# A change to a kernel

A Trainium2 kernel in Tile. Each change is traced through the code before it is run; then its result is given, and at the end why.

## The reference

~~~python
import numpy as np
import jax
import jax.numpy as jnp
def _softmax(x, axis=-1):
    return jax.nn.softmax(x, axis=axis)
def _gelu(x):
    return jax.nn.gelu(x, approximate=True)
def _silu(x):
    return jax.nn.silu(x)
def _sigmoid(x):
    return jax.nn.sigmoid(x)
def _layernorm(x, axis=-1, eps=1e-05):
    m = jnp.mean(x, axis=axis, keepdims=True)
    v = jnp.var(x, axis=axis, keepdims=True)
    return (x - m) / jnp.sqrt(v + eps)
def _scatter_add(tgt, idx, src, axis=0):
    return tgt.at[idx].add(src)
def _segment_sum(src, seg, n):
    return jax.ops.segment_sum(src, seg, n)
kernel_name = 'mk_macaron_d1_jaxref_r8_b32a26'
def setup_inputs(seed: int=0):
    np.random.seed(seed)
    _w = jnp.asarray
    def _L0_attn_setup():
        import jax, jax.numpy as jnp
        import numpy as np
        D_MODEL = 256
        N_HEADS = 16
        HEAD_DIM = D_MODEL // N_HEADS
        ROPE_THETA = 10000.0
        BATCH = 2
        SEQ_LEN = 256
        def _apply_rope(x):
            S = x.shape[2]
            inv_freq = 1.0 / ROPE_THETA ** (jnp.arange(0, HEAD_DIM, 2, dtype=jnp.float32) / HEAD_DIM)
            t = jnp.arange(S, dtype=jnp.float32)
            freqs = jnp.outer(t, inv_freq)
            cos = jnp.cos(freqs)
            sin = jnp.sin(freqs)
            x1 = x[..., 0::2]
            x2 = x[..., 1::2]
            rot = jnp.stack([x1 * cos - x2 * sin, x1 * sin + x2 * cos], axis=-1)
            return rot.reshape(x.shape)
        key = jax.random.key(seed)
        ks = jax.random.split(key, 5)
        scale = 1.0 / np.sqrt(D_MODEL)
        x = jax.random.normal(ks[0], (BATCH, SEQ_LEN, D_MODEL), dtype=jnp.float32)
        Wq = jax.random.normal(ks[1], (D_MODEL, D_MODEL), dtype=jnp.float32) * scale
        Wk = jax.random.normal(ks[2], (D_MODEL, D_MODEL), dtype=jnp.float32) * scale
        Wv = jax.random.normal(ks[3], (D_MODEL, D_MODEL), dtype=jnp.float32) * scale
        Wo = jax.random.normal(ks[4], (D_MODEL, D_MODEL), dtype=jnp.float32) * scale
        return {'x': x, 'Wq': Wq, 'Wk': Wk, 'Wv': Wv, 'Wo': Wo}
    _L0_attn_in = _L0_attn_setup()
    def _L0_ffn_setup():
        import jax, jax.numpy as jnp
        import numpy as np
        EPS = 1e-08
        def _bit_quant(w):
            scale = jnp.maximum(jnp.mean(jnp.abs(w)), EPS)
            w_ternary = jnp.clip(jnp.round(w / scale), -1.0, 1.0)
            return w + jax.lax.stop_gradient(w_ternary - w)
        key = jax.random.key(seed)
        k = jax.random.split(key, 5)
        emb, dff = (256, 1024)
        B, S = (4, 256)
        x = jax.random.normal(k[0], (B, S, emb), dtype=jnp.float32)
        w1 = jax.random.normal(k[1], (dff, emb), dtype=jnp.float32) * 0.02
        b1 = jax.random.normal(k[2], (dff,), dtype=jnp.float32) * 0.02
        w2 = jax.random.normal(k[3], (emb, dff), dtype=jnp.float32) * 0.02
        b2 = jax.random.normal(k[4], (emb,), dtype=jnp.float32) * 0.02
        return {'x': x, 'w1': w1, 'b1': b1, 'w2': w2, 'b2': b2}
    _L0_ffn_in = _L0_ffn_setup()
    _d = {'L0_attn_x': _L0_attn_in['x'], 'L0_attn_Wq': _L0_attn_in['Wq'], 'L0_attn_Wk': _L0_attn_in['Wk'], 'L0_attn_Wv': _L0_attn_in['Wv'], 'L0_attn_Wo': _L0_attn_in['Wo'], 'L0_ffn_w1': _L0_ffn_in['w1'], 'L0_ffn_b1': _L0_ffn_in['b1'], 'L0_ffn_w2': _L0_ffn_in['w2'], 'L0_ffn_b2': _L0_ffn_in['b2']}
    _x0 = _d['L0_attn_x']
    _d['L0_attn_x'] = jax.random.normal(jax.random.fold_in(jax.random.key(seed), 1), (16, 256, 256), dtype=_x0.dtype)
    del _x0
    return _d
def reference(L0_attn_x, L0_attn_Wq, L0_attn_Wk, L0_attn_Wv, L0_attn_Wo, L0_ffn_w1, L0_ffn_b1, L0_ffn_w2, L0_ffn_b2):
    def _L0_attn_ref(x, Wq, Wk, Wv, Wo):
        import jax, jax.numpy as jnp
        import numpy as np
        D_MODEL = 256
        N_HEADS = 16
        HEAD_DIM = D_MODEL // N_HEADS
        ROPE_THETA = 10000.0
        BATCH = 2
        SEQ_LEN = 256
        def _apply_rope(x):
            S = x.shape[2]
            inv_freq = 1.0 / ROPE_THETA ** (jnp.arange(0, HEAD_DIM, 2, dtype=jnp.float32) / HEAD_DIM)
            t = jnp.arange(S, dtype=jnp.float32)
            freqs = jnp.outer(t, inv_freq)
            cos = jnp.cos(freqs)
            sin = jnp.sin(freqs)
            x1 = x[..., 0::2]
            x2 = x[..., 1::2]
            rot = jnp.stack([x1 * cos - x2 * sin, x1 * sin + x2 * cos], axis=-1)
            return rot.reshape(x.shape)
        B, S, _ = x.shape
        q = (x @ Wq.T).reshape(B, S, N_HEADS, HEAD_DIM).transpose(0, 2, 1, 3)
        k = (x @ Wk.T).reshape(B, S, N_HEADS, HEAD_DIM).transpose(0, 2, 1, 3)
        v = (x @ Wv.T).reshape(B, S, N_HEADS, HEAD_DIM).transpose(0, 2, 1, 3)
        q = _apply_rope(q)
        k = _apply_rope(k)
        scores = jnp.einsum('bhqd,bhkd->bhqk', q, k) / np.sqrt(HEAD_DIM).astype(np.float32)
        causal = jnp.tril(jnp.ones((S, S), dtype=bool))
        scores = jnp.where(causal, scores, -jnp.inf)
        attn = jax.nn.softmax(scores, axis=-1)
        out = jnp.einsum('bhqk,bhkd->bhqd', attn, v)
        out = out.transpose(0, 2, 1, 3).reshape(B, S, N_HEADS * HEAD_DIM)
        return out @ Wo.T
    def _L0_ffn_ref(x, w1, b1, w2, b2):
        import jax, jax.numpy as jnp
        import numpy as np
        EPS = 1e-08
        def _bit_quant(w):
            scale = jnp.maximum(jnp.mean(jnp.abs(w)), EPS)
            w_ternary = jnp.clip(jnp.round(w / scale), -1.0, 1.0)
            return w + jax.lax.stop_gradient(w_ternary - w)
        w1q = _bit_quant(w1)
        w2q = _bit_quant(w2)
        h = jnp.einsum('bsd,fd->bsf', x, w1q) + b1
        h = jax.nn.gelu(h, approximate=False)
        return jnp.einsum('bsf,df->bsd', h, w2q) + b2
    x = L0_attn_x
    x = x + 0.5 * _L0_ffn_ref(_layernorm(x, axis=-1), L0_ffn_w1, L0_ffn_b1, L0_ffn_w2, L0_ffn_b2)
    x = x + _L0_attn_ref(_layernorm(x, axis=-1), L0_attn_Wq, L0_attn_Wk, L0_attn_Wv, L0_attn_Wo)
    x = x + 0.5 * _L0_ffn_ref(_layernorm(x, axis=-1), L0_ffn_w1, L0_ffn_b1, L0_ffn_w2, L0_ffn_b2)
    return x
_drawn_inputs = setup_inputs
def setup_inputs(seed=0):
    import zlib
    import numpy as np
    out = dict(_drawn_inputs(seed))
    spreads = {}
    factors = {'L0_attn_Wq': 8.0,
     'L0_attn_Wk': 8.0,
     'L0_attn_Wv': 8.0,
     'L0_attn_Wo': 8.0,
     'L0_ffn_b1': 8.0,
     'L0_ffn_b2': 200.0}
    for name, (base, spread) in spreads.items():
        noise = np.random.default_rng([zlib.crc32(name.encode()), seed]).standard_normal(out[name].shape)
        drawn = base * np.exp(spread * noise) if base else spread * noise
        out[name] = jnp.asarray(drawn.astype(out[name].dtype))
    for name, factor in factors.items():
        out[name] = (out[name] * factor).astype(out[name].dtype)
    return out
~~~

## The kernel

This version passes the check below.

~~~python
from contextlib import ExitStack
import concourse.bass as bass
import concourse.tile as tile
from concourse import mybir
from concourse.masks import make_causal_mask, make_identity
from concourse._compat import with_exitstack
FP = mybir.dt.float32
AF = mybir.ActivationFunctionType
ALU = mybir.AluOpType
AX = mybir.AxisListType
PSUM = bass.MemoryType.PSUM
P = 128
D = 256
KC = D // P
FF = 1024
NFC = FF // P
H = 16
HD = D // H
S = 256
LN_EPS = 1e-5
QUANT_EPS = 1e-8
MASKED = -1e30
@with_exitstack
def kernel_body(
    ctx: ExitStack,
    tc: tile.TileContext,
    x: bass.AP,
    wqkvT: bass.AP,
    woT: bass.AP,
    w1T: bass.AP,
    b1T: bass.AP,
    w2T: bass.AP,
    b2: bass.AP,
    rope_c: bass.AP,
    rope_s: bass.AP,
    out: bass.AP,
):
    nc = tc.nc
    NT = x.shape[0]
    NB = NT // S
    NTILE = NT // P
    BT = 4
    TB = BT * P
    NBLK = NT // TB
    const = ctx.enter_context(tc.tile_pool(name="const", bufs=1))
    state = ctx.enter_context(tc.tile_pool(name="state", bufs=1))
    w1q = const.tile([P, KC, FF], FP, name="w1q")
    w2q = const.tile([P, NFC, D], FP, name="w2q")
    wqkv = const.tile([P, KC, 3 * D], FP, name="wqkv")
    wo = const.tile([P, KC, D], FP, name="wo")
    b1_sb = const.tile([P, NFC], FP, name="b1_sb")
    b2_sb = const.tile([P, D], FP, name="b2_sb")
    cos_sb = const.tile([P, 2, HD], FP, name="cos_sb")
    sin_sb = const.tile([P, 2, HD], FP, name="sin_sb")
    xs = [state.tile([P, BT, D], FP, name=f"x_{i}") for i in range(NBLK)]
    nc.sync.dma_start(out=w1q, in_=w1T.rearrange("(k p) f -> p k f", p=P))
    nc.scalar.dma_start(out=w2q, in_=w2T.rearrange("(k p) d -> p k d", p=P))
    for i in range(NBLK):
        nc.sync.dma_start(
            out=xs[i],
            in_=x[i * TB : (i + 1) * TB, :].rearrange("(n p) d -> p n d", p=P),
        )
    nc.scalar.dma_start(out=b1_sb, in_=b1T)
    nc.scalar.dma_start(out=b2_sb, in_=b2.to_broadcast([P, D]))
    nc.scalar.dma_start(out=wqkv, in_=wqkvT.rearrange("(k p) f -> p k f", p=P))
    nc.scalar.dma_start(out=wo, in_=woT.rearrange("(k p) f -> p k f", p=P))
    nc.scalar.dma_start(out=cos_sb, in_=rope_c.rearrange("(c p) d -> p c d", p=P))
    nc.scalar.dma_start(out=sin_sb, in_=rope_s.rearrange("(c p) d -> p c d", p=P))
    ident = const.tile([P, P], FP, name="ident")
    make_identity(nc, ident)
    averaging = const.tile([P, P], FP, name="averaging")
    nc.gpsimd.memset(averaging, 1.0 / (D * FF))
    eps_sb = const.tile([P, 1], FP, name="eps_sb")
    nc.gpsimd.memset(eps_sb, LN_EPS)
    mask_q = const.tile([P, P], FP, name="mask_q")
    make_causal_mask(nc, mask_q, mask_val=MASKED)
    mask_k = const.tile([P, P], FP, name="mask_k")
    nc.gpsimd.memset(mask_k, 0.0)
    nc.gpsimd.affine_select(
        out=mask_k,
        in_=mask_k,
        compare_op=ALU.is_ge,
        fill=MASKED,
        base=0,
        pattern=[[1, P]],
        channel_multiplier=-1,
    )
    strips = [state.tile([P, 2, 2 * H, 32], FP, name=f"strips_{i}") for i in range(2)]
    vals = [state.tile([P, 2, H, P], FP, name=f"vals_{i}") for i in range(3)]
    def head_columns(t, c, base, n):
        at = t[:, c, :, :]
        return bass.AP(
            tensor=at.tensor, offset=at.offset + base, ap=[at.ap[0], [1024, 2], [144, n], [1, HD]]
        )
    for i in range(2):
        nc.gpsimd.memset(strips[i], 0.0)
        nc.gpsimd.memset(strips[i][:, :, H:, HD : HD + 1], 1.0)
    for v in vals:
        nc.gpsimd.memset(v, 0.0)
        for c in range(2):
            nc.gpsimd.memset(head_columns(v, c, 64, 4), 1.0)
            nc.gpsimd.memset(head_columns(v, c, 512, 4), 1.0)
    mv = [state.tile([P, NTILE, 2], FP, name=f"mv_{i}") for i in range(3)]
    rstd = [state.tile([P, NTILE], FP, name=f"rstd_{i}") for i in range(3)]
    small = ctx.enter_context(tc.tile_pool(name="small", bufs=4))
    def tokens(n):
        return xs[n // BT][:, n % BT, :]
    def stats(ln, n):
        st = small.tile([P, 6], FP, name="st")
        nc.vector.bn_stats(st, tokens(n))
        nc.vector.bn_aggr(mv[ln][:, n, :], st)
    def finish_stats(ln):
        sd = small.tile([P, NTILE], FP, name="sd")
        nc.scalar.activation(sd, mv[ln][:, :, 1], AF.Sqrt, bias=eps_sb)
        nc.vector.reciprocal(rstd[ln], sd)
    def normalize(ln, n, to):
        nc.vector.tensor_scalar(
            to,
            tokens(n),
            mv[ln][:, n, 0:1],
            rstd[ln][:, n : n + 1],
            ALU.subtract,
            ALU.mult,
        )
    with tc.tile_pool(name="quant", bufs=2) as qp, tc.tile_pool(
        name="quant_ps", bufs=2, space=PSUM
    ) as qps:
        for w in (w1q, w2q):
            flat = w.rearrange("p a b -> p (a b)")
            total = small.tile([P, 1], FP, name="total")
            nc.vector.tensor_reduce(total, flat, AX.X, ALU.add, apply_absolute_value=True)
            mean = qps.tile([P, 1], FP, name="mean")
            nc.tensor.matmul(mean, averaging, total, start=True, stop=True)
            half = small.tile([P, 2], FP, name="half")
            nc.vector.tensor_scalar(half[:, 0:1], mean, QUANT_EPS, 0.5, ALU.max, ALU.mult)
            nc.vector.tensor_scalar(half[:, 1:2], mean, QUANT_EPS, -0.5, ALU.max, ALU.mult)
            above = qp.tile([P, KC * FF], FP, name="above")
            nc.vector.tensor_scalar(above, flat, half[:, 0:1], None, ALU.is_gt)
            minus = qp.tile([P, KC * FF], FP, name="minus")
            nc.vector.scalar_tensor_tensor(
                minus, flat, half[:, 1:2], above, ALU.is_lt, ALU.subtract
            )
            nc.vector.tensor_add(minus, minus, flat)
            nc.vector.tensor_sub(flat, flat, minus)
        for n in range(NTILE):
            stats(0, n)
        finish_stats(0)
    def ffn(ln, after):
        with tc.tile_pool(name=f"ffn{ln}", bufs=2) as pool, tc.tile_pool(
            name=f"ffn{ln}_tp", bufs=2, space=PSUM
        ) as ps_t, tc.tile_pool(name=f"ffn{ln}_h", bufs=4, space=PSUM) as ps_h, tc.tile_pool(
            name=f"ffn{ln}_y", bufs=2, space=PSUM
        ) as ps_y:
            def prepare(i):
                xn = pool.tile([P, BT, D], FP, name="xn")
                for t in range(BT):
                    normalize(ln, i * BT + t, xn[:, t, :])
                xnT = pool.tile([P, KC, TB], FP, name="xnT")
                for k in range(KC):
                    tp = ps_t.tile([P, TB], FP, name="tp")
                    for t in range(BT):
                        nc.tensor.transpose(
                            tp[:, t * P : (t + 1) * P], xn[:, t, k * P : (k + 1) * P], ident
                        )
                    nc.vector.tensor_copy(xnT[:, k, :], tp)
                return xnT
            def up(i, xnT):
                hT = pool.tile([P, NFC, TB], FP, name="hT")
                for f in range(NFC):
                    h = ps_h.tile([P, TB], FP, name="h")
                    for k in range(KC):
                        nc.tensor.matmul(
                            h,
                            w1q[:, k, f * P : (f + 1) * P],
                            xnT[:, k, :],
                            start=(k == 0),
                            stop=(k == KC - 1),
                        )
                    nc.scalar.activation(hT[:, f, :], h, AF.Gelu, bias=b1_sb[:, f : f + 1])
                return hT
            def down(i, hT):
                for t in range(BT):
                    y = ps_y.tile([P, D], FP, name="y")
                    for f in range(NFC):
                        nc.tensor.matmul(
                            y,
                            hT[:, f, t * P : (t + 1) * P],
                            w2q[:, f, :],
                            start=(f == 0),
                            stop=(f == NFC - 1),
                        )
                    yb = pool.tile([P, D], FP, name="yb")
                    nc.vector.tensor_add(yb, y, b2_sb)
                    xt = xs[i][:, t, :]
                    nc.vector.scalar_tensor_tensor(xt, yb, 0.5, xt, ALU.mult, ALU.add)
                    after(i, t)
            xnT = prepare(0)
            waiting = None
            for i in range(NBLK):
                hT = up(i, xnT)
                if i + 1 < NBLK:
                    xnT = prepare(i + 1)
                if waiting is not None:
                    down(*waiting)
                waiting = (i, hT)
            down(*waiting)
    ffn(0, lambda i, t: stats(1, i * BT + t))
    finish_stats(1)
    with tc.tile_pool(name="proj", bufs=2) as pp, tc.tile_pool(
        name="heads", bufs=2
    ) as hp, tc.tile_pool(name="probs", bufs=3) as prp, tc.tile_pool(
        name="ps_sc", bufs=2, space=PSUM
    ) as ps_sc, tc.tile_pool(name="ps_av", bufs=2, space=PSUM) as ps_av, tc.tile_pool(
        name="ps_mm", bufs=2, space=PSUM
    ) as ps_mm:
        qT, kT, mT, oT, av = {}, {}, {}, {}, {}
        def project(b):
            xn = pp.tile([P, 2, D], FP, name="xn_a")
            for c in range(2):
                normalize(1, 2 * b + c, xn[:, c, :])
            tp = ps_mm.tile([P, KC, S], FP, name="mm")
            for k in range(KC):
                for c in range(2):
                    nc.tensor.transpose(
                        tp[:, k, c * P : (c + 1) * P], xn[:, c, k * P : (k + 1) * P], ident
                    )
            xnT = pp.tile([P, KC, S], FP, name="xnT_a")
            nc.scalar.copy(xnT, tp)
            for c in range(2):
                qk = ps_mm.tile([P, 2 * H, HD], FP, name="mm")
                v = ps_mm.tile([P, 2, 8, HD], FP, name="mm")
                for to, cols in ((qk, slice(0, 2 * D)), (v, slice(2 * D, 3 * D))):
                    for k in range(KC):
                        nc.tensor.matmul(
                            to,
                            xnT[:, k, c * P : (c + 1) * P],
                            wqkv[:, k, cols],
                            start=(k == 0),
                            stop=(k == KC - 1),
                        )
                t1 = pp.tile([P, 2 * H, HD], FP, name="t1")
                t2 = pp.tile([P, 2 * H, HD], FP, name="t2")
                cos = cos_sb[:, c, :].unsqueeze(1)
                sin = sin_sb[:, c, :].unsqueeze(1)
                nc.vector.tensor_mul(t1, qk, cos.to_broadcast([P, 2 * H, HD]))
                for o in range(2):
                    nc.vector.tensor_mul(
                        t2[:, :, o::2],
                        qk[:, :, 1 - o :: 2],
                        sin[:, :, o::2].to_broadcast([P, 2 * H, HD // 2]),
                    )
                nc.gpsimd.tensor_add(strips[b % 2][:, c, :, 0:HD], t1, t2)
                nc.scalar.copy(head_columns(vals[b % 3], c, 0, 8), v)
        def turn(b, to, first, groups):
            tp = ps_mm.tile([P, 2, S], FP, name="mm")
            for n, g in enumerate(groups):
                for c in range(2):
                    h = first + 4 * g
                    nc.tensor.transpose(
                        tp[:, n, c * P : (c + 1) * P],
                        strips[b % 2][:, c, h : h + 4, :].rearrange("p h d -> p (h d)"),
                        ident,
                    )
            nc.scalar.copy(to[:, groups[0] : groups[-1] + 1, :], tp)
        def turn_all(b):
            qT[b] = hp.tile([P, 4, S], FP, name="qT")
            kT[b] = hp.tile([P, 4, S], FP, name="kT", bufs=3)
            for groups in ((0, 1), (2, 3)):
                turn(b, qT[b], 0, groups)
                turn(b, kT[b], H, groups)
        def turn_max(b, half):
            if half == 0:
                mT[b] = hp.tile([P, 4, S], FP, name="mT")
            turn(b, mT[b], 0, (2 * half, 2 * half + 1))
        def diagonals(sc):
            return sc.rearrange("p h (d w) -> p h d w", w=2 * P)[:, :, :, 0:P]
        def mask_diagonals(sc, mask):
            nc.vector.tensor_add(
                diagonals(sc),
                diagonals(sc),
                mask.unsqueeze(1).unsqueeze(1).to_broadcast([P, 2, 2, P]),
            )
        def maxima(b, p):
            sc = ps_sc.tile([P, 2, 512], FP, name="sc")
            for j in range(2):
                h = 2 * p + j
                rows, g = slice(32 * (h % 4), 32 * (h % 4) + HD), h // 4
                for c in range(2):
                    nc.tensor.matmul(
                        sc[:, j, c * P : c * P + (c + 1) * P],
                        qT[b][rows, g, c * P : (c + 1) * P],
                        kT[b][rows, g, 0 : (c + 1) * P],
                        start=True,
                        stop=True,
                    )
            mask_diagonals(sc, mask_q)
            for c in range(2):
                nc.vector.tensor_reduce(
                    strips[b % 2][:, c, 2 * p : 2 * p + 2, HD],
                    sc[:, :, c * P : c * P + (c + 1) * P],
                    AX.X,
                    ALU.max,
                    negate=True,
                )
        def weights(b, p):
            sc = ps_sc.tile([P, 2, 512], FP, name="sc")
            for j in range(2):
                h = 2 * p + j
                rows, g = slice(32 * (h % 4), 32 * (h % 4) + HD + 1), h // 4
                for c in range(2):
                    nc.tensor.matmul(
                        sc[:, j, c * S : S + c * P],
                        kT[b][rows, g, c * P : (c + 1) * P],
                        mT[b][rows, g, c * P : S],
                        start=True,
                        stop=True,
                    )
            mask_diagonals(sc, mask_k)
            pT = prp.tile([P, 2, S + P], FP, name="pT")
            nc.scalar.activation(pT, sc[:, :, 0 : S + P], AF.Exp, scale=HD**-0.5)
            return pT
        def attend(b, p, pT):
            if p % 2 == 0:
                av[b] = ps_av.tile([P, S], FP, name="av")
            for j in range(2):
                for c in range(2):
                    nc.tensor.matmul(
                        av[b][:, c * P : S],
                        vals[b % 3][:, c, 2 * p + j, :],
                        pT[:, j, c * S : S + c * P],
                        start=(p % 2 == 0 and j == 0 and c == 0),
                        stop=(p % 2 == 1 and j == 1 and c == 1),
                    )
            if p % 2 == 1:
                g = p // 2
                if g == 0:
                    oT[b] = pp.tile([P, KC, S], FP, name="oT")
                own = slice(64 * (g % 2), 64 * (g % 2) + 64)
                other = slice(64 - 64 * (g % 2), 128 - 64 * (g % 2))
                inv = pp.tile([P, S], FP, name="inv")
                nc.vector.reciprocal(inv[own, :], av[b][other, :])
                nc.vector.tensor_mul(oT[b][own, g // 2, :], av[b][own, :], inv[own, :])
        def project_out(b):
            y = ps_mm.tile([P, 2, D], FP, name="mm")
            for c in range(2):
                for k in range(KC):
                    nc.tensor.matmul(
                        y[:, c, :],
                        oT[b][:, k, c * P : (c + 1) * P],
                        wo[:, k, :],
                        start=(k == 0),
                        stop=(k == KC - 1),
                    )
            at = 2 * b % BT
            xt = xs[2 * b // BT][:, at : at + 2, :]
            nc.vector.tensor_add(xt, y, xt)
            for c in range(2):
                stats(2, 2 * b + c)
        NP = H // 2
        project(0)
        turn_all(0)
        waiting = None
        for b in range(NB + 1):
            for p in range(NP):
                pT = weights(b - 1, p) if b > 0 else None
                if b < NB:
                    maxima(b, p)
                if waiting is not None:
                    attend(*waiting)
                waiting = (b - 1, p, pT) if b > 0 else None
                if p == 1 and b > 0:
                    turn_max(b - 1, 1)
                if p == 2:
                    if b > 1:
                        project_out(b - 2)
                    if b + 1 < NB:
                        project(b + 1)
                if p == 5:
                    if b + 1 < NB:
                        turn_all(b + 1)
                    if b < NB:
                        turn_max(b, 0)
        attend(*waiting)
        project_out(NB - 1)
    finish_stats(2)
    def store(i, t):
        if t == BT - 1:
            nc.sync.dma_start(
                out=out[i * TB : (i + 1) * TB, :].rearrange("(n p) d -> p n d", p=P),
                in_=xs[i],
            )
    ffn(2, store)
def _rope_tables():
    import numpy as np
    inv_freq = (
        1.0 / np.float32(10000.0) ** (np.arange(0, HD, 2, dtype=np.float32) / np.float32(HD))
    ).astype(np.float32)
    freqs = np.outer(np.arange(S, dtype=np.float32), inv_freq).astype(np.float32)
    cos, sin = np.cos(freqs), np.sin(freqs)
    c = np.stack([cos, cos], axis=-1).reshape(S, HD)
    s = np.stack([-sin, sin], axis=-1).reshape(S, HD)
    return np.ascontiguousarray(c, np.float32), np.ascontiguousarray(s, np.float32)
def kernel(**inputs):
    import numpy as np
    import concourse.bacc as bacc
    from concourse.bass_utils import run_bass_kernel_spmd
    a = {name: np.asarray(v) for name, v in inputs.items()}
    x = a["L0_attn_x"]
    rope_c, rope_s = _rope_tables()
    arrays = {
        "x": x.reshape(-1, D),
        "wqkvT": np.concatenate(
            [a["L0_attn_Wq"].T, a["L0_attn_Wk"].T, a["L0_attn_Wv"].T], axis=1
        ),
        "woT": a["L0_attn_Wo"].T,
        "w1T": a["L0_ffn_w1"].T,
        "b1T": a["L0_ffn_b1"].reshape(NFC, P).T,
        "w2T": a["L0_ffn_w2"].T,
        "b2": a["L0_ffn_b2"].reshape(1, D),
        "rope_c": rope_c,
        "rope_s": rope_s,
    }
    arrays = {f"in_{name}_dram": np.ascontiguousarray(v) for name, v in arrays.items()}
    nc = bacc.Bacc("TRN2", target_bir_lowering=False, num_devices=1)
    args = [
        nc.dram_tensor(name, v.shape, mybir.dt.from_np(v.dtype), kind="ExternalInput").ap()
        for name, v in arrays.items()
    ]
    args.append(nc.dram_tensor("out_0_dram", (x.shape[0] * S, D), FP, kind="ExternalOutput").ap())
    with tile.TileContext(nc) as tc:
        kernel_body(tc, *args)
    r = run_bass_kernel_spmd(nc, [arrays], core_ids=[0])
    return r.results[0]["out_0_dram"].reshape(x.shape)
~~~

## The check

Each version is built for the chip and then run in the instruction-level simulator with its race detector on. The run must end, and the outputs must be finite and agree with the reference within bounds. A version can fail by a data race, a semaphore race, a deadlock, NaN or inf, wrong values, a read of memory that it has not written, or a refusal by the build. The simulator fills memory that was never written with NaN and refuses most reads of bytes that still belong to an earlier tile. Tile gives a tile its slot at its first write; tiles of one tag take their slots in the order in which the code first writes them, while other ready work may be reordered; a deadlock over slots is found when the kernel is built.

## Change 1, to the kernel above

~~~diff
--- before.py
+++ after.py
@@ -5,6 +5,7 @@
 from concourse.masks import make_causal_mask, make_identity
 from concourse._compat import with_exitstack
 FP = mybir.dt.float32
+FR = mybir.dt.float32r
 AF = mybir.ActivationFunctionType
 ALU = mybir.AluOpType
 AX = mybir.AxisListType
@@ -70,36 +71,23 @@
     make_identity(nc, ident)
     averaging = const.tile([P, P], FP, name="averaging")
     nc.gpsimd.memset(averaging, 1.0 / (D * FF))
-    eps_sb = const.tile([P, 1], FP, name="eps_sb")
-    nc.gpsimd.memset(eps_sb, LN_EPS)
     mask_q = const.tile([P, P], FP, name="mask_q")
     make_causal_mask(nc, mask_q, mask_val=MASKED)
-    mask_k = const.tile([P, P], FP, name="mask_k")
-    nc.gpsimd.memset(mask_k, 0.0)
-    nc.gpsimd.affine_select(
-        out=mask_k,
-        in_=mask_k,
-        compare_op=ALU.is_ge,
-        fill=MASKED,
-        base=0,
-        pattern=[[1, P]],
-        channel_multiplier=-1,
-    )
+    mask_r = const.tile([P, 2, P], FR, name="mask_r")
+    for i in range(2):
+        nc.vector.tensor_copy(mask_r[:, i, :], mask_q)
+    ident_r = const.tile([P, P], FR, name="ident_r")
+    nc.vector.tensor_copy(ident_r, ident)
+    power = const.tile([P, BT], FP, name="power")
+    nc.gpsimd.memset(power, -0.5)
     strips = [state.tile([P, 2, 2 * H, 32], FP, name=f"strips_{i}") for i in range(2)]
-    vals = [state.tile([P, 2, H, P], FP, name=f"vals_{i}") for i in range(3)]
-    def head_columns(t, c, base, n):
-        at = t[:, c, :, :]
-        return bass.AP(
-            tensor=at.tensor, offset=at.offset + base, ap=[at.ap[0], [1024, 2], [144, n], [1, HD]]
-        )
+    vals = [state.tile([P, 2, H, 32], FP, name=f"vals_{i}") for i in range(4)]
     for i in range(2):
         nc.gpsimd.memset(strips[i], 0.0)
         nc.gpsimd.memset(strips[i][:, :, H:, HD : HD + 1], 1.0)
     for v in vals:
         nc.gpsimd.memset(v, 0.0)
-        for c in range(2):
-            nc.gpsimd.memset(head_columns(v, c, 64, 4), 1.0)
-            nc.gpsimd.memset(head_columns(v, c, 512, 4), 1.0)
+        nc.gpsimd.memset(v[:, :, :, HD : HD + 1], 1.0)
     mv = [state.tile([P, NTILE, 2], FP, name=f"mv_{i}") for i in range(3)]
     rstd = [state.tile([P, NTILE], FP, name=f"rstd_{i}") for i in range(3)]
     small = ctx.enter_context(tc.tile_pool(name="small", bufs=4))
@@ -109,10 +97,14 @@
         st = small.tile([P, 6], FP, name="st")
         nc.vector.bn_stats(st, tokens(n))
         nc.vector.bn_aggr(mv[ln][:, n, :], st)
-    def finish_stats(ln):
-        sd = small.tile([P, NTILE], FP, name="sd")
-        nc.scalar.activation(sd, mv[ln][:, :, 1], AF.Sqrt, bias=eps_sb)
-        nc.vector.reciprocal(rstd[ln], sd)
+    def finish_stats(ln, first, n):
+        var = small.tile([P, BT], FP, name="var")
+        nc.gpsimd.tensor_scalar(
+            var[:, 0:n], mv[ln][:, first : first + n, 1], LN_EPS, 1.0, ALU.add, ALU.mult
+        )
+        nc.gpsimd.tensor_tensor(
+            rstd[ln][:, first : first + n], var[:, 0:n], power[:, 0:n], ALU.pow
+        )
     def normalize(ln, n, to):
         nc.vector.tensor_scalar(
             to,
@@ -142,9 +134,6 @@
             )
             nc.vector.tensor_add(minus, minus, flat)
             nc.vector.tensor_sub(flat, flat, minus)
-        for n in range(NTILE):
-            stats(0, n)
-        finish_stats(0)
     def ffn(ln, after):
         with tc.tile_pool(name=f"ffn{ln}", bufs=2) as pool, tc.tile_pool(
             name=f"ffn{ln}_tp", bufs=2, space=PSUM
@@ -152,6 +141,10 @@
             name=f"ffn{ln}_y", bufs=2, space=PSUM
         ) as ps_y:
             def prepare(i):
+                if ln == 0:
+                    for t in range(BT):
+                        stats(0, i * BT + t)
+                    finish_stats(0, i * BT, BT)
                 xn = pool.tile([P, BT, D], FP, name="xn")
                 for t in range(BT):
                     normalize(ln, i * BT + t, xn[:, t, :])
@@ -204,17 +197,21 @@
                     down(*waiting)
                 waiting = (i, hT)
             down(*waiting)
-    ffn(0, lambda i, t: stats(1, i * BT + t))
-    finish_stats(1)
+    def after_first(i, t):
+        stats(1, i * BT + t)
+        if t == BT - 1:
+            finish_stats(1, i * BT, BT)
+    ffn(0, after_first)
     with tc.tile_pool(name="proj", bufs=2) as pp, tc.tile_pool(
         name="heads", bufs=2
-    ) as hp, tc.tile_pool(name="probs", bufs=3) as prp, tc.tile_pool(
+    ) as hp, tc.tile_pool(name="probs", bufs=4) as prp, tc.tile_pool(
         name="ps_sc", bufs=2, space=PSUM
-    ) as ps_sc, tc.tile_pool(name="ps_av", bufs=2, space=PSUM) as ps_av, tc.tile_pool(
-        name="ps_mm", bufs=2, space=PSUM
+    ) as ps_sc, tc.tile_pool(name="ps_av", bufs=1, space=PSUM) as ps_av, tc.tile_pool(
+        name="ps_mm", bufs=3, space=PSUM
     ) as ps_mm:
-        qT, kT, mT, oT, av = {}, {}, {}, {}, {}
-        def project(b):
+        xnT, qT, kT, mT, av, o, oT = {}, {}, {}, {}, {}, {}, {}
+        pT = {}
+        def turn_x(b):
             xn = pp.tile([P, 2, D], FP, name="xn_a")
             for c in range(2):
                 normalize(1, 2 * b + c, xn[:, c, :])
@@ -224,33 +221,33 @@
                     nc.tensor.transpose(
                         tp[:, k, c * P : (c + 1) * P], xn[:, c, k * P : (k + 1) * P], ident
                     )
-            xnT = pp.tile([P, KC, S], FP, name="xnT_a")
-            nc.scalar.copy(xnT, tp)
-            for c in range(2):
-                qk = ps_mm.tile([P, 2 * H, HD], FP, name="mm")
-                v = ps_mm.tile([P, 2, 8, HD], FP, name="mm")
-                for to, cols in ((qk, slice(0, 2 * D)), (v, slice(2 * D, 3 * D))):
-                    for k in range(KC):
-                        nc.tensor.matmul(
-                            to,
-                            xnT[:, k, c * P : (c + 1) * P],
-                            wqkv[:, k, cols],
-                            start=(k == 0),
-                            stop=(k == KC - 1),
-                        )
-                t1 = pp.tile([P, 2 * H, HD], FP, name="t1")
-                t2 = pp.tile([P, 2 * H, HD], FP, name="t2")
-                cos = cos_sb[:, c, :].unsqueeze(1)
-                sin = sin_sb[:, c, :].unsqueeze(1)
-                nc.vector.tensor_mul(t1, qk, cos.to_broadcast([P, 2 * H, HD]))
-                for o in range(2):
-                    nc.vector.tensor_mul(
-                        t2[:, :, o::2],
-                        qk[:, :, 1 - o :: 2],
-                        sin[:, :, o::2].to_broadcast([P, 2 * H, HD // 2]),
-                    )
-                nc.gpsimd.tensor_add(strips[b % 2][:, c, :, 0:HD], t1, t2)
-                nc.scalar.copy(head_columns(vals[b % 3], c, 0, 8), v)
+            xnT[b] = pp.tile([P, KC, S], FP, name="xnT_a")
+            nc.scalar.copy(xnT[b], tp)
+        def project(b, c):
+            qk = ps_mm.tile([P, 2 * H, HD], FP, name="mm")
+            v = ps_mm.tile([P, H, HD], FP, name="mm")
+            for to, cols in ((qk, slice(0, 2 * D)), (v, slice(2 * D, 3 * D))):
+                for k in range(KC):
+                    nc.tensor.matmul(
+                        to,
+                        xnT[b][:, k, c * P : (c + 1) * P],
+                        wqkv[:, k, cols],
+                        start=(k == 0),
+                        stop=(k == KC - 1),
+                    )
+            t1 = pp.tile([P, 2 * H, HD], FP, name="t1")
+            t2 = pp.tile([P, 2 * H, HD], FP, name="t2")
+            cos = cos_sb[:, c, :].unsqueeze(1)
+            sin = sin_sb[:, c, :].unsqueeze(1)
+            nc.vector.tensor_mul(t1, qk, cos.to_broadcast([P, 2 * H, HD]))
+            for i in range(2):
+                nc.vector.tensor_mul(
+                    t2[:, :, i::2],
+                    qk[:, :, 1 - i :: 2],
+                    sin[:, :, i::2].to_broadcast([P, 2 * H, HD // 2]),
+                )
+            nc.gpsimd.tensor_add(strips[b % 2][:, c, :, 0:HD], t1, t2)
+            nc.scalar.copy(vals[b % 4][:, c, :, 0:HD], v)
         def turn(b, to, first, groups):
             tp = ps_mm.tile([P, 2, S], FP, name="mm")
             for n, g in enumerate(groups):
@@ -262,84 +259,117 @@
                         ident,
                     )
             nc.scalar.copy(to[:, groups[0] : groups[-1] + 1, :], tp)
-        def turn_all(b):
-            qT[b] = hp.tile([P, 4, S], FP, name="qT")
-            kT[b] = hp.tile([P, 4, S], FP, name="kT", bufs=3)
-            for groups in ((0, 1), (2, 3)):
-                turn(b, qT[b], 0, groups)
-                turn(b, kT[b], H, groups)
+        def turn_qk(b, half):
+            if half == 0:
+                qT[b] = hp.tile([P, 4, S], FP, name="qT")
+                kT[b] = hp.tile([P, 4, S], FP, name="kT", bufs=3)
+            groups = (2 * half, 2 * half + 1)
+            turn(b, qT[b], 0, groups)
+            turn(b, kT[b], H, groups)
         def turn_max(b, half):
             if half == 0:
                 mT[b] = hp.tile([P, 4, S], FP, name="mT")
             turn(b, mT[b], 0, (2 * half, 2 * half + 1))
-        def diagonals(sc):
-            return sc.rearrange("p h (d w) -> p h d w", w=2 * P)[:, :, :, 0:P]
-        def mask_diagonals(sc, mask):
-            nc.vector.tensor_add(
-                diagonals(sc),
-                diagonals(sc),
-                mask.unsqueeze(1).unsqueeze(1).to_broadcast([P, 2, 2, P]),
+        def diagonals(t):
+            return t.rearrange("p h (d w) -> p h d w", w=2 * P)[:, :, :, 0:P]
+        def scores(bw, pw, bm, pm):
+            w = ps_sc.tile([P, 2, 512], FP, name="sc_w", bufs=1) if bw is not None else None
+            m = ps_sc.tile([P, 2, 512], FP, name="sc_m", bufs=1) if bm is not None else None
+            for c in range(2):
+                for j in range(2):
+                    if w is not None:
+                        h = 2 * pw + j
+                        rows, g = slice(32 * (h % 4), 32 * (h % 4) + HD + 1), h // 4
+                        nc.tensor.matmul(
+                            w[:, j, c * S : S + c * P],
+                            kT[bw][rows, g, c * P : (c + 1) * P],
+                            mT[bw][rows, g, c * P : S],
+                            start=(c == 0),
+                            stop=(c == 1),
+                        )
+                    if m is not None:
+                        h = 2 * pm + j
+                        rows, g = slice(32 * (h % 4), 32 * (h % 4) + HD), h // 4
+                        nc.tensor.matmul(
+                            m[:, j, c * P : c * P + (c + 1) * P],
+                            qT[bm][rows, g, c * P : (c + 1) * P],
+                            kT[bm][rows, g, 0 : (c + 1) * P],
+                            start=(c == 0),
+                            stop=False,
+                        )
+            if m is not None:
+                for j in range(2):
+                    nc.tensor.matmul(
+                        diagonals(m)[:, j, :, :], ident_r, mask_r, start=False, stop=True
+                    )
+                for c in range(2):
+                    nc.vector.tensor_reduce(
+                        strips[bm % 2][:, c, 2 * pm : 2 * pm + 2, HD],
+                        m[:, :, c * P : c * P + (c + 1) * P],
+                        AX.X,
+                        ALU.max,
+                        negate=True,
+                    )
+            if w is not None:
+                t = prp.tile([P, 2, 512], FP, name="pT")
+                nc.scalar.activation(
+                    t[:, :, 0 : S + P], w[:, :, 0 : S + P], AF.Exp, scale=HD**-0.5
+                )
+                nc.gpsimd.affine_select(
+                    out=diagonals(t),
+                    in_=diagonals(t),
+                    compare_op=ALU.is_ge,
+                    fill=0.0,
+                    base=0,
+                    pattern=[[0, 2], [0, 2], [1, P]],
+                    channel_multiplier=-1,
+                )
+                pT[bw, pw] = t
+        def attend(b, g):
+            if g % 2 == 0:
+                av[b] = ps_av.tile([P, 2, S], FP, name="av")
+            for c in range(2):
+                for r in range(4):
+                    nc.tensor.matmul(
+                        av[b][32 * r : 32 * r + 32, g % 2, c * P : S],
+                        vals[b % 4][:, c, 4 * g + r, :],
+                        pT[b, 2 * g + r // 2][:, r % 2, c * S : S + c * P],
+                        start=(c == 0),
+                        stop=(c == 1),
+                    )
+            if g % 2 == 1:
+                avs = pp.tile([P, 2, S], FP, name="avs")
+                nc.scalar.copy(avs, av[b])
+                av[b] = avs
+        def divide(b, half):
+            if half == 0:
+                o[b] = pp.tile([P, 2, H, HD], FP, name="o")
+            tp = ps_mm.tile([P, 2, 8, 32], FP, name="mm")
+            for c in range(2):
+                for n in range(2):
+                    nc.tensor.transpose(
+                        tp[:, c, 4 * n : 4 * n + 4, :].rearrange("p h d -> p (h d)"),
+                        av[b][:, n, c * P : (c + 1) * P],
+                        ident,
+                    )
+            inv = pp.tile([P, 2, 8, 1], FP, name="inv")
+            nc.vector.reciprocal(inv, tp[:, :, :, HD : HD + 1])
+            nc.vector.tensor_mul(
+                o[b][:, :, 8 * half : 8 * half + 8, :],
+                tp[:, :, :, 0:HD],
+                inv.to_broadcast([P, 2, 8, HD]),
             )
-        def maxima(b, p):
-            sc = ps_sc.tile([P, 2, 512], FP, name="sc")
-            for j in range(2):
-                h = 2 * p + j
-                rows, g = slice(32 * (h % 4), 32 * (h % 4) + HD), h // 4
+        def turn_out(b):
+            tp = ps_mm.tile([P, KC, S], FP, name="mm")
+            for k in range(KC):
                 for c in range(2):
-                    nc.tensor.matmul(
-                        sc[:, j, c * P : c * P + (c + 1) * P],
-                        qT[b][rows, g, c * P : (c + 1) * P],
-                        kT[b][rows, g, 0 : (c + 1) * P],
-                        start=True,
-                        stop=True,
-                    )
-            mask_diagonals(sc, mask_q)
-            for c in range(2):
-                nc.vector.tensor_reduce(
-                    strips[b % 2][:, c, 2 * p : 2 * p + 2, HD],
-                    sc[:, :, c * P : c * P + (c + 1) * P],
-                    AX.X,
-                    ALU.max,
-                    negate=True,
-                )
-        def weights(b, p):
-            sc = ps_sc.tile([P, 2, 512], FP, name="sc")
-            for j in range(2):
-                h = 2 * p + j
-                rows, g = slice(32 * (h % 4), 32 * (h % 4) + HD + 1), h // 4
-                for c in range(2):
-                    nc.tensor.matmul(
-                        sc[:, j, c * S : S + c * P],
-                        kT[b][rows, g, c * P : (c + 1) * P],
-                        mT[b][rows, g, c * P : S],
-                        start=True,
-                        stop=True,
-                    )
-            mask_diagonals(sc, mask_k)
-            pT = prp.tile([P, 2, S + P], FP, name="pT")
-            nc.scalar.activation(pT, sc[:, :, 0 : S + P], AF.Exp, scale=HD**-0.5)
-            return pT
-        def attend(b, p, pT):
-            if p % 2 == 0:
-                av[b] = ps_av.tile([P, S], FP, name="av")
-            for j in range(2):
-                for c in range(2):
-                    nc.tensor.matmul(
-                        av[b][:, c * P : S],
-                        vals[b % 3][:, c, 2 * p + j, :],
-                        pT[:, j, c * S : S + c * P],
-                        start=(p % 2 == 0 and j == 0 and c == 0),
-                        stop=(p % 2 == 1 and j == 1 and c == 1),
-                    )
-            if p % 2 == 1:
-                g = p // 2
-                if g == 0:
-                    oT[b] = pp.tile([P, KC, S], FP, name="oT")
-                own = slice(64 * (g % 2), 64 * (g % 2) + 64)
-                other = slice(64 - 64 * (g % 2), 128 - 64 * (g % 2))
-                inv = pp.tile([P, S], FP, name="inv")
-                nc.vector.reciprocal(inv[own, :], av[b][other, :])
-                nc.vector.tensor_mul(oT[b][own, g // 2, :], av[b][own, :], inv[own, :])
+                    nc.tensor.transpose(
+                        tp[:, k, c * P : (c + 1) * P],
+                        o[b][:, c, 8 * k : 8 * k + 8, :].rearrange("p h d -> p (h d)"),
+                        ident,
+                    )
+            oT[b] = pp.tile([P, KC, S], FP, name="oT")
+            nc.scalar.copy(oT[b], tp)
         def project_out(b):
             y = ps_mm.tile([P, 2, D], FP, name="mm")
             for c in range(2):
@@ -356,33 +386,56 @@
             nc.vector.tensor_add(xt, y, xt)
             for c in range(2):
                 stats(2, 2 * b + c)
-        NP = H // 2
-        project(0)
-        turn_all(0)
-        waiting = None
-        for b in range(NB + 1):
-            for p in range(NP):
-                pT = weights(b - 1, p) if b > 0 else None
-                if b < NB:
-                    maxima(b, p)
-                if waiting is not None:
-                    attend(*waiting)
-                waiting = (b - 1, p, pT) if b > 0 else None
-                if p == 1 and b > 0:
-                    turn_max(b - 1, 1)
-                if p == 2:
-                    if b > 1:
-                        project_out(b - 2)
-                    if b + 1 < NB:
-                        project(b + 1)
-                if p == 5:
-                    if b + 1 < NB:
-                        turn_all(b + 1)
-                    if b < NB:
-                        turn_max(b, 0)
-        attend(*waiting)
-        project_out(NB - 1)
-    finish_stats(2)
+            finish_stats(2, 2 * b, 2)
+        def turn_of(b, p):
+            up, now, past, last = (n if 0 <= n < NB else None for n in (b + 1, b, b - 1, b - 2))
+            if p == 0:
+                if last is not None:
+                    attend(last, 3)
+                if past is not None:
+                    turn_max(past, 1)
+            if p == 1:
+                if last is not None:
+                    divide(last, 1)
+                if up is not None:
+                    turn_x(up)
+            if p == 2:
+                if last is not None:
+                    turn_out(last)
+                if past is not None:
+                    attend(past, 0)
+            if p == 3 and up is not None:
+                project(up, 0)
+            if p == 4:
+                if past is not None:
+                    attend(past, 1)
+                if last is not None:
+                    project_out(last)
+            if p == 5:
+                if past is not None:
+                    divide(past, 0)
+                if up is not None:
+                    project(up, 1)
+            if p == 6:
+                if past is not None:
+                    attend(past, 2)
+                if now is not None:
+                    turn_max(now, 0)
+                if up is not None:
+                    turn_qk(up, 0)
+            if p == 7 and up is not None:
+                turn_qk(up, 1)
+        turn_x(0)
+        for c in range(2):
+            project(0, c)
+        for half in range(2):
+            turn_qk(0, half)
+        for b in range(NB + 2):
+            for p in range(H // 2):
+                bw, bm = (n if 0 <= n < NB else None for n in (b - 1, b))
+                if bw is not None or bm is not None:
+                    scores(bw, p, bm, p ^ 1)
+                turn_of(b, p)
     def store(i, t):
         if t == BT - 1:
             nc.sync.dma_start(
~~~

### Trace

1. Hunks in order.
 - `FR` names float32r.
 - `eps_sb` and `mask_k` go. `mask_r`, `ident_r` (FR) and `power` come.
 - `vals` becomes four tiles `[P, 2, H, 32]` with ones in column 16.
 - `finish_stats(ln, first, n)` moves to GpSimd with `ALU.pow`. LN 0 statistics move into `prepare`, and LN 1 into `after_first`.
 - PSUM pools: `sc_w` 1, `sc_m` 1, `av` 1, `mm` 3. `probs` has bufs=4.
 - `project` splits into `turn_x` and `project(b, c)`.
 - `scores` replaces `maxima` and `weights`. The causal mask for maxima becomes a matmul, and the mask for weights becomes an `affine_select` after Exp.
 - `attend` is rewritten, and `divide` and `turn_out` are new. `turn_of` schedules, over `range(NB + 2)`.

2. PSUM banks. `sc_w` and `sc_m` are `[P, 2, 512]` fp32, two banks each, so 4. `av` is 2·256·4 = 2048 B, 1 bank. `mm` is at most 2048 B, 3 banks. The sum is 8, which fits. In SBUF `vals` shrinks from 3·16 KiB to 4·4 KiB, which outweighs pT's extra bytes and the small new tiles.

3. Statistics. `finish_stats` reads `mv[ln][:, first : first + n, 1]`. For LN 0, the four `stats` calls write exactly those columns first. For LN 1, t == 3 closes block i. For LN 2, `finish_stats(2, 2 * b, 2)` follows two `stats`. `power` is filled with -0.5 for 4 columns and n is 4 or 2. Operands are all SBUF, so GpSimd may read them. rstd = (var + eps)^-0.5. NTILE = 32 columns are all written across 16 batches.

4. Do the bits in `sc_m` survive? Bank j: c=0 writes columns 0:128 with start, which clears the bank. c=1 writes 128:384 without start, with bits clear, so it overwrites. The mask matmul writes columns 0:128 and 256:384 through `diagonals(m)[:, j, :, :]`, shape [P, 2, P], with bits set, so it adds. Identity times -1e30 gives the mask, and zeros times -1e30 are zero, so nothing becomes NaN. Both operands are FR and are written by `tensor_copy` into FR tiles. The reductions read 0:128 and 128:384, all written.

5. Row tiles in `scores`, p=0: pw=0 gives heads 0 and 1, rows 0 and 32; pm=1 gives heads 2 and 3, rows 64 and 96. Each row tile has its own bank (w0, w1, m0, m1). The Trainium skill's page "PSUM" forbids different row tiles in one bank at once. Within one bank c=0 and c=1 share a row tile, and the mask matmul spans all rows, so it overlaps every row group. A middle trip, p=5, pm=4: heads 10, 11 on rows 64, 96 against 8, 9 on rows 0, 32. The separation holds.

6. Is the maximum column ready when turned? By p=6 of trip b, pairs 1, 0, 3, 2, 5, 4, 7 are done. `turn_max(now, 0)` needs pairs 0 to 3. `turn_max(past, 1)` at p=0 of the next trip needs pairs 4 to 7, all done. Weights for pairs 4 to 7 begin at p=4. `project(up, ...)` at p=3 and 5 writes the strips of batch b-1, whose last read was p=0. Closed by the `p == 0` branch.

7. Slots. kT: b-1 (weights), b (maxima) and b+1 (written at p=6) make three, with bufs=3. mT and qT need two. pT: at p=2 pairs 0, 1, 2 are live, then `attend(past, 0)` frees two. At p=0 the next pair 0 joins 6 and 7, so at most three of four. `av` is copied out by `nc.scalar.copy(avs, av[b])` before the next `g % 2 == 0`. `project` holds two `mm` slots of three, each freed by its own readers. No cycle over slots appears.

8. `attend`: `start=(c == 0)` on quadrant r clears bits of the bank there, also for the finished g-even half. That half receives no further sum, and its data stays. c=1 adds into columns 128:256 for keys 128 on. All 128 partitions and both halves are written before the copy. `divide`: head 4n+r lands in `tp[:, c, 4n+r, :]`, with column 16 the sum. `turn_out` reads o after `divide(last, 1)`. `vals` batch b+1 overwrites b-3, last read at p=0 of trip b-1. Tail: b = NB+1 has last = NB-1 and finishes through p=4.

9. Exp now precedes the mask: `t[:, :, 0 : S + P], w[:, :, 0 : S + P], AF.Exp, scale=HD**-0.5`. The subtracted maximum covers only keys k ≤ q. Can an entry with k > q exceed it by over about 88 after scaling? `L0_attn_Wq` and `L0_attn_Wk` carry factor 8. With normalized x, each q component has spread 256^0.5 · 8/16 = 8. A dot product over 16 has spread 64·4 = 256, times 0.25 gives 64. For q=0 the maximum is the single score s(0,0). The largest of 127 future scores lies around 64·2.5 above zero, so for q=0 the exponent is about 160 in a typical head, over 16 heads and 16 batches. e^160 is beyond fp32's 3.4e38. The activation therefore writes +inf into the diagonal blocks of pT, on every schedule.

10. Does the inf reach an output? `affine_select` with pattern `[1, P]`, channel_multiplier -1, keeps column q ≥ partition k and fills 0.0 elsewhere. It covers columns 0:128 and 256:384 of both heads, which is every masked entry. It is a selection, not a product, so inf would become 0 and the sums in `attend` would be finite. Columns 384:512 are neither written nor read. The inf thus stands in pT as an instruction's result and is removed afterwards. The old code added `mask_k` at -1e30 before Exp, so no such value arose.

11. Weighing. Layout, slots, bits and order close. The one certain anomaly is step 9: inf out of Exp for unmasked future keys, met in the second trip of the attention loop. Whether it fails depends on the check counting inf on the way and not only in the output, which the printed code does not decide. Since NaN or inf is listed as a failure by itself, E is forecast ahead of a pass.

Verdict before the run: it produces NaN or inf (chance of passing: 36 in 100).

### Result

The version produced NaN or inf.

~~~text
NonfiniteError: dt.float32@sc_w_1442_set:[[1024, 128], [512, 2], [1, 384]]_acted has 98 nonfinite elements, 0.09969075520833333%
~~~

## Trying a fix

Step 9 found it: `sc_w` is the tile that `AF.Exp` reads, and `[[1024, 128], [512, 2], [1, 384]]` is that read. The 98 nonfinite results are 98 of 128·2·384 = 98304. Future-key scores must be bounded before Exp; legitimate scores are at most about zero.

~~~diff
--- before.py
+++ after.py
@@ -312,4 +312,5 @@
                     )
             if w is not None:
+                nc.vector.tensor_scalar(diagonals(w), diagonals(w), 0.0, None, ALU.min)
                 t = prp.tile([P, 2, 512], FP, name="pT")
                 nc.scalar.activation(
~~~

Every future key lies in `diagonals(w)`, all of whose columns are written. The minimum with 0.0 limits Exp there to 1, and `affine_select` still zeroes those entries. Allowed scores already have their row maximum subtracted, so they change at most by rounding. No tile or PSUM bank is added. The instruction takes one PSUM tensor and writes fp32 in place. The remaining risk is a later fault in `attend`, `divide` or `turn_out`, hidden because the run stopped early. Chance of passing: 85 in 100.

The patched version passed the check.

The run confirms that bounding the scores before Exp removes the nonfinite result, and nothing later failed; the patched version was not run on a chip. "Every future key lies in `diagonals(w)`" is too wide: keys 128 to 255 are not scored at all for queries 0 to 127. The patch cures the fault, but puts back a vector instruction over the `sc_w` diagonals in each pair, a kind of work the change had removed.

## Why change 1 failed

The deciding rule is read from the message, since the check's text does not spell it out: a nonfinite result of the activation fails the version even where a later instruction overwrites it. Before the change `mask_diagonals(sc, mask_k)` protected this Exp, since it put -1e30 on the future keys first and Exp gave 0 there. On a chip the fill of `affine_select` likely replaces each inf, so probably only the checker objects; this was not run.

The trace in hindsight. Step 9 decided it, and its arithmetic (8, 256, 64) recounts.

Step 11 left open whether inf on the way counts; the first result settles that it does. Step 10, that the inf "would become 0", rests on the fill semantics of `affine_select` and was not run to the output. The patched version passed with the layout, statistics and schedule of change 1, which supports steps 2 to 8 in the simulator only.

To carry over. When a mask moves from before an Exp to after it, check whether the subtracted maximum also bounds the masked entries; if it covers only the kept keys, size the largest scaled excess of a masked score over that maximum against the fp32 limit near 88.
